# A change to a kernel

A Trainium2 kernel in raw Bass. Each change is traced through the code before it is run; then its result is given, and at the end why.

## The inputs

From the reference program:

~~~python
kernel_name = 'mk_seq_postln_d1_jaxref_r8_0a2040'
~~~

The reference program's inputs, by name, type and shape:

~~~text
L0_attn_x: float32 [8, 512, 128]
L0_attn_wq: float32 [128, 128]
L0_attn_w_down: float32 [128, 64]
L0_attn_wk_up: float32 [64, 128]
L0_attn_wv_up: float32 [64, 128]
L0_attn_wo: float32 [128, 128]
L0_ffn_norm_weight: float32 [128]
L0_ffn_router_w: float32 [8, 128]
L0_ffn_sw1: float32 [128, 512]
L0_ffn_sb1: float32 [512]
L0_ffn_sw2: float32 [512, 128]
L0_ffn_sb2: float32 [128]
L0_ffn_ew1: float32 [8, 128, 512]
L0_ffn_eb1: float32 [8, 512]
L0_ffn_ew2: float32 [8, 512, 128]
L0_ffn_eb2: float32 [8, 128]
~~~

## The kernel

This version passes the check below. Parts that the changes do not touch are left out, as marked.

~~~python
from contextlib import ExitStack
import numpy as np
import concourse.bass as bass
from concourse import mybir
F32 = mybir.dt.float32
BF16 = mybir.dt.bfloat16
F32R = mybir.dt.float32r
U32 = mybir.dt.uint32
ACT = mybir.ActivationFunctionType
ALU = mybir.AluOpType
AXIS_X = mybir.AxisListType.X
P = 128
N_HEAD = 16
PAGE = 32
ROPE_THETA = 10000.0
TOPK = 2
LN_EPS = 1e-5
RMS_EPS = 1e-8
TOPK_EPS = 1e-6
HALF = 64
PARTS = 3
TERMS = [(0, 1), (1, 0), (0, 0), (2, 0), (0, 2), (1, 1)]
COPIES = [[slice(0, 5, 2), slice(1, 6, 4), slice(3, 4)], [slice(1, 4), slice(0, 6, 5), slice(4, 5)]]
MASK_BIG = -1.0e38
class Engine:
    def __init__(self, engine):
        self.engine, self.past = engine, {}
    def wait_ge(self, sem, value):
        if value > self.past.get(sem.name, 0):
            self.past[sem.name] = value
            self.engine.wait_ge(sem, value)
def due(starts, step, offset=0):
    of = lambda b: offset if isinstance(offset, int) else offset[max(0, b + 3 - len(starts))]
    return [b for b, first in starts.items() if first + of(b) == step]
def build(nc, x, xT_in, wq2, w_downT, wkv_up, wo, norm_weight, router_wT, sw1, sw2, sb2, b1T_in,
          ew1, ew2, eb2, rope_cos, rope_sin, stack_rows, identb_in, ident_in,
          before_in, prior_in, region_in, thresholds_in, upto_in, tile_index_in, token_in, out):
    B, T, E = x.shape
    L = w_downT.shape[0]
    D = E // N_HEAD
    NE, _, H = ew1.shape
    assert E == P and D == 8 and T == 512
    QT = T // P
    NT = B * QT
    HT = H // P
    NP = N_HEAD // 2
    GH = 4
    NG = N_HEAD // GH
    PPB = P // PAGE
    N_MASK = QT * (PPB - 1)
    ROWS_CONST = PARTS + N_MASK
    ROW_TERM = PARTS
    ROW_MASK = ROW_TERM + D * len(TERMS)
    DEPTH = ROW_MASK + N_MASK
    assert DEPTH <= HALF
    SCALE = 1.0 / float(np.sqrt(D))
    VW = 32
    PAIR = 2 * D
    SLOTS = 10
    LAG = 34
    NSTACK = 3
    FT = 2 * P
    ROWS = NT * P + FT
    N_TILES = NT * P * TOPK // FT + NE - 1
    MAX_E_TILES = NT * P // FT
    NPROB = 12
    N_SHARED = NT // 2
    FINAL = [(b, b + 2) for b in range(0, B - 2, 2)] + [(B - 2, B - 1), (B - 1, B)]
    ROW_W = E + 4
    GROUPS = B * NG
    PER_B = NG * SLOTS
    PER_H = PER_B // 2
    STEPS = GROUPS * SLOTS + LAG + 10
    PROJECT = [{b: PER_B * b - (63 if b else 51) for b in range(B)}, {b: PER_B * b - (63 if b else 90) for b in range(B)}]
    FOLD = PROJECT[1][0] + 6
    FIRST = FOLD
    LOADS = [{b: PER_B * b - (23 if b else 32) for b in range(B)}, {b: PER_B * b - (23 if b else 51) for b in range(B)}]
    TOKENS = {b: PER_B * b + 64 for b in range(B)}
    WEIGHTS = {f: PER_B * 7 + (4 if f < 3 else 24 if f in (3, NE) else 44) for f in range(NE + 1)}
    MAXIMA = {(b, half): PER_B * b + PER_H * (half + 1) for b in range(B) for half in range(2)}
    VALUES = {b: PER_B * b + 12 for b in range(B)}
    FINISH = {b: PER_B * (b + 2) for b in range(B)}
    SPLIT = {f: STEPS + 7 * f + (2 if f else -6) for f in range(NE + 1)}
    SHARED = {m: STEPS + 7 * m for m in range(N_SHARED)}
    PLAIN, COS, SWAPPED, SIN = (0, 12), (2, 14), (2, 15), (4, 17)
    ROPE, HIGH, REST1, MID, LOW, STORE = (5, 19), (8, 23), (10, 25), (11, 26), (12, 27), (18, 38)
    HEADS, SHARES_OF = ((4, 4, 0), (6, 6, 1)), (8, 8, 2)
    ATTN_T, ATTN_T_OUT, WO, ADD = (14, 14, 5), (16, 16, 6), (24, 24, 12), (26, 26, 13)
    STATS, AGGR, NORM, XN = ((27, 27, 14), (28, 28, 14)), (30, 30, 15), (46, 46, 16), (55, 55, 17)
    XN_T, XN_T_OUT, XN_LO = (66, 60, 40), (68, 61, 41), (84, 66, 43)
    ROUTER, GATE, TOKEN = (76, 66, 47), (77, 67, 48), (73, 62, 45)
    SIGMOID, ABOVE, EQUAL = ((83, 68, 49), (84, 68, 49)), (85, 69, 50), (86, 69, 50)
    TIES, SUM, ORDER, CHOOSE = (87, 70, 51), (89, 70, 51), (90, 71, 52), (91, 71, 52)
    PICK, SHARES, RANK = ((92, 72, 53), (93, 72, 53)), ((94, 73, 54), (95, 73, 54)), (96, 74, 55)
    AHEAD, ROWS_OF, ROW, META = (98, 75, 56), ((102, 76, 57), (103, 76, 57)), (104, 77, 58), (105, 77, 58)
    SCATTER = [(106 + 2 * n, 80 + 4 * n, 59 + 2 * n) for n in range(TOPK * QT)]
    PLAN = FINISH[B - 1] + META[2] + 1
    LAST = SHARED[N_SHARED - 1] + 10
# ... lines 99 to 139 left out
    with ctx:
        def sb(name, shape, dt=F32, side="left"):
            return ctx.enter_context(nc.sbuf_tensor(name, shape, dt, side=side))
        def sem(name):
            return ctx.enter_context(nc.semaphore(name))
        psum = ctx.enter_context(nc.psum_tensor("psum", [P, 8, 512], F32))
        EXP_BANKS, MAX_BANKS, PV_BANK, MISC_BANKS = (0, 1, 2), (3, 4), 5, (6, 7)
        x_tok = sb("x_tok", [P, NT, E])
        ident = sb("ident", [P, P])
# ... lines 149 to 166 left out
        minus_half = sb("minus_half", [P, 2 * QT])
        before = sb("before", [P, NE, NE], BF16)
        W = H + HT * E
        Q_WORDS = K_WORDS = NP * T // 2
        S_WORDS = Q_WORDS + K_WORDS
        recycled = sb("recycled", [P, max(2 * S_WORDS, (NE + 1) * W)])
        w_sb = recycled[:, 0:(NE + 1) * W].rearrange("p (f w) -> p f w", w=W)
        FIRST_FFNS = S_WORDS // W
# ... lines 175 to 197 left out
        def asb(name, shape, dt=F32):
            return att.enter_context(nc.sbuf_tensor(name, shape, dt))
# ... lines 200 to 206 left out
        V_BLOCK = GH * VW + PAIR
# ... lines 208 to 242 left out
        f_stats = sb("f_stats", [P, 2, QT, 6])
        f_moments = sb("f_moments", [P, NT, 2])
        f_rstd = sb("f_rstd", [P, NT])
        f_shift = sb("f_shift", [P, NT])
        y_pair = recycled[:, 0:B * TOPK * QT * E].rearrange("p (b k q e) -> p b k q e", b=B, k=TOPK, q=QT)
        scr_qk = nc.dram_tensor("scr_qk", [B, 2, 2, len(TERMS), HALF, T], BF16, kind="Internal").ap()
        xs_dram = nc.dram_tensor("xs_dram", [NE * ROWS + FT, ROW_W], F32, kind="Internal").ap()
        ys_dram = nc.dram_tensor("ys_dram", [TOPK * NT * P + 3 * FT, E], F32, kind="Internal").ap()
        scr_m = nc.dram_tensor("scr_m", [B, 2, PARTS * N_HEAD // 2, T], BF16, kind="Internal").ap()
# ... lines 252 to 270 left out
        s_route, s_rows = sem("route"), sem("rows")
        s_scatter = [sem(f"scatter{i}") for i in range(3)]
        s_whi, s_wlo = sem("w_hi"), sem("w_lo")
        s_plan, s_table = sem("plan"), sem("table")
        s_regend, s_pad, s_padtile, s_token = sem("region_end"), sem("pad"), sem("pad_tile"), sem("token")
        s_spill = sem("spill")
        s_xs = [sem(f"xs_in{i}") for i in range(3)]
        s_ys = [sem(f"ys_out{i}") for i in range(3)]
        s_turn, s_xhi, s_xlo, s_w1, s_w2 = (sem(n) for n in ("x_turned", "x_hi", "x_lo", "w1", "w2"))
        s_hid, s_g, s_o, s_y = sem("hid"), sem("g"), sem("o"), sem("y")
        s_meta, s_ready = sem("y_meta"), sem("y_ready")
        s_bias, s_ysum, s_comb = sem("bias"), sem("y_sum"), sem("combined")
        s_yin = [sem(f"y_in{b}") for b in range(B)]
        s_fvar, s_frstd, s_final, s_out = sem("f_var"), sem("f_rstd"), sem("final"), sem("out")
        pe, act, dve, pool, sp = (Engine(e) for e in (nc.tensor, nc.scalar, nc.vector, nc.gpsimd, nc.sync))
        N_LATE = 16 * 14
        N_ROWS = 16 * 6
        N_STORE = 16 * 2 * PARTS
        def pool_did(*key):
            return s_pool, pooled[key] + 1
        def first_did(job, s):
            return s_first, 4 * (1 - s) + ("rope", "rest1", "mid", "low").index(job) + 1
        def spare_bank(key):
            return psum[:, MISC_BANKS[spare[key] % 2], :]
        def full(key):
            return s_full[spare[key] % 2], spare[key] // 2 + 1
        def freed(key):
            return s_free[spare[key] % 2], spare[key] // 2 + 1
        def bank_before(key):
            return s_free[spare[key] % 2], spare[key] // 2
        def load_of(b, half):
            return 16 * (6, 4)[half] * (b // NSTACK + 1)
        def maxima_of(b, half):
            return 32 * (2 * (b // NSTACK) + half + 1)
        def probs_at(G, s):
            return (G * SLOTS + s) % NPROB
        PV_PIECES = [(0, 0, 2 * P), (0, 2 * P, T), (1, P, 5 * P // 2), (1, 5 * P // 2, T), (3, 3 * P, T), (2, 2 * P, T)]
        def pv_of_slot(G, s):
            return 6 * G + (2 if s < GH else 5 if s < 2 * GH else 6)
        def exp_plan(g, s):
            if s < GH:
                return [(g * GH + (s ^ 1), 0, 0)]
            if s < 2 * GH:
                return [(g * GH + (s - GH ^ 1), 1, 0), (g * GH + (s - GH ^ 1), 3, 3 * P)]
            return [(g * GH + (2 * GH + 1 - s) + 2 * i, 2, 2 * P * i) for i in range(2)]
        def max_plan(g, s):
            if s < GH:
                return [(g * GH + s, 3, 0)]
            if s < 2 * GH:
                return [(g * GH + s - GH, 2, 0), (g * GH + s - GH, 0, 3 * P)]
            return [(g * GH + (s - 2 * GH) + 2 * i, 1, 2 * P * i) for i in range(2)]
        def scores_at(step):
            return (*divmod(step - LAG, SLOTS), *divmod(step, SLOTS))
        pair_of = lambda m: slice(2 * m, 2 * m + 2)
        rows_of = lambda dram, first: dram[bass.ds(first, FT), :].rearrange("(j p) e -> p j e", p=P)
        def after_attention(engine):
            engine.wait_ge(*full(("rank", B - 1)))
            engine.wait_ge(*freed(("router", B - 1)))
            engine.wait_ge(s_rows, B)
            engine.wait_ge(*pool_did("xn_lo", B - 1))
            engine.wait_ge(s_outT, GROUPS // 2)
        def sync_program():
            dma = nc.sync.dma_start
            def load_xT(b):
                dma(xT[b % NSTACK][:, :], xT_in[b]).then_inc(s_xT[b % NSTACK], 16)
            def place_rows(i):
                bf = lambda s, first, n: (stack_rows[s, first:first + n, :].bitcast(BF16).unsqueeze(1)
                                          .broadcast_to([n, NP, T]))
                for hp in range(2):
                    r = HALF * hp
                    dma(k_stack[i][r:r + PARTS, :, :], bf(1, 0, PARTS)).then_inc(s_rows_in[i], 16)
                    dma(k_stack[i][r + ROW_MASK:r + DEPTH, :, :], bf(1, PARTS, N_MASK)).then_inc(s_rows_in[i], 16)
                    dma(q_stack[i][r + ROW_MASK:r + DEPTH, :, :], bf(0, PARTS, N_MASK)).then_inc(s_rows_in[i], 16)
            def load_first_rows(b):
                i = b % NSTACK
                if b >= NSTACK:
                    sp.wait_ge(s_exp_full, PER_B * (b - NSTACK + 1))
                for hp in range(2):
                    dma(q_stack[i][HALF * hp:HALF * hp + PARTS, :, :],
                        stack_rows[0, 0:PARTS, :].bitcast(BF16).unsqueeze(1).broadcast_to([PARTS, NP, T])
                        ).then_inc(s_stack[0][i], 16)
            def load_stack(b, s, half):
                i = b % NSTACK
                heads = slice(half * NP // 2, (half + 1) * NP // 2)
                sp.wait_ge(s_store[s], N_STORE * (b + 1))
                for hp in range(2):
                    r = HALF * hp + ROW_TERM
                    dma((q_stack, k_stack)[s][i][r:r + D * len(TERMS), heads, :],
                        scr_qk[b, s, hp].rearrange("n (d j) t -> (n d) j t", d=D)[:, heads, :]
                        ).then_inc(s_stack[half][i], 16)
            def load_weights(f):
                w1, w2 = (sw1, sw2) if f == 0 else (ew1[f - 1], ew2[f - 1])
                dma(w_sb[:, f, 0:H], w1).then_inc(s_weights, 16)
                dma(w_sb[:, f, H:W].rearrange("p (t o) -> p t o", o=E),
                    w2.rearrange("(t p) o -> p t o", p=P)).then_inc(s_weights, 16)
# ... lines 366 to 374 left out
            for step in range(FIRST, LAST):
                for b, half in due(MAXIMA, step, 3):
                    sp.wait_ge(*freed(("maxima", b, half)))
                    dma(scr_m[b, half], mT[half][:, :]).then_inc(s_mst[half], 16)
                    sp.wait_ge(s_mst[half], 16 * (b + 1))
                    sp.wait_ge(s_max, PER_B * b + PER_H * (half + 1))
                    for hp in range(2):
                        dma(q_stack[b % NSTACK][HALF * hp:HALF * hp + PARTS, 4 * half:4 * half + 4, :],
                            scr_m[b, half].rearrange("(c j h) t -> h c j t", c=PARTS, h=2)[hp]
                            ).then_inc(s_mld[b % NSTACK], 16)
                for s in range(2):
                    for b in due(PROJECT[s], step, STORE[s]):
                        for c, job in enumerate(("high", "mid", "low")):
                            if c == 0:
                                sp.wait_ge(s_high[s], b + 1)
                            else:
                                sp.wait_ge(*pool_did(job, b, s) if b else first_did(job, s))
                            for hp in range(2):
                                rows = slice(HALF * hp, HALF * (hp + 1))
# ... lines 394 to 403 left out
                for b in due(VALUES, step, 2):
                    if b + NSTACK < B:
                        sp.wait_ge(*full(("values", b)))
                        load_xT(b + NSTACK)
                if step == LOADS[0][0] + 1:
                    place_rows(1)
                    load_xT(2)
                if step == PER_H + 5:
                    dma(ident[:, :], ident_in).then_inc(s_late, 16)
                    for dst, src in ((wo_sb[:, :], wo), (nw_col[:, :], norm_weight.rearrange("(p a) -> p a", a=1)),
                                     (rwT_raw[:, :], router_wT), (b1T[:, :], b1T_in),
# ... lines 415 to 427 left out
                for f, first in WEIGHTS.items():
                    if step == first:
                        sp.wait_ge(s_exp_full, PER_B * (B - 1 if FIRST_FFNS <= f < 2 * FIRST_FFNS else B - 2))
                        load_weights(f)
            sp.wait_ge(s_padtile, 1)
            dma(rows_of(xs_dram, NE * ROWS), pad[:, :, :]).then_inc(s_pad, 16)
            sp.wait_ge(s_regend, 1)
            for e_ in range(NE):
                first = nc.sync.value_load(region_end[0:1, e_:e_ + 1], min_val=0, max_val=NE * ROWS - FT)
                dma(rows_of(xs_dram, first), pad[:, :, :]).then_inc(s_pad, 16)
            after_attention(sp)
            for u in range(N_TILES):
                sp.wait_ge(s_table, 1)
                row = nc.sync.value_load(table[0:1, 1, u:u + 1], min_val=0, max_val=NE * ROWS)
                sp.wait_ge(s_pad, 16 * (NE + 1))
                for i in range(3):
                    sp.wait_ge(s_scatter[i], 16 * TOPK * QT * len(range(i, B, 3)))
                sp.wait_ge(s_turn, u - 2)
                sp.wait_ge(s_meta, 5 * (u - 2))
                dma(x_in[u % 3][:, :, :], rows_of(xs_dram, row)).then_inc(s_xs[u % 3], 16)
            for r in range(3):
                sp.wait_ge(s_ys[r], 16 * 2 * len(range(r, N_TILES, 3)))
            sp.wait_ge(s_o, N_SHARED + N_TILES)
            sp.wait_ge(s_w2, N_TILES)
            sp.wait_ge(s_wlo, NE + 1)
            for b in range(B):
                for k in range(TOPK):
                    first = k * NT * P + b * T
                    dma(y_pair[:, b, k, :, :],
                        ys_dram[first:first + T, :].rearrange("(q p) e -> p q e", p=P)).then_inc(s_yin[b], 16)
            out_v = out.rearrange("b (q p) e -> b p q e", p=P)
            for b in range(B):
                sp.wait_ge(s_final, QT * (b + 1))
                dma(out_v[b], x_tok[:, b * QT:(b + 1) * QT, :]).then_inc(s_out, 16)
            sp.wait_ge(s_out, 16 * B)
        def tensor_program():
            mm, turn = nc.tensor.matmul, nc.tensor.transpose
            def exp_scores(G, s, i):
                b, g = divmod(G, NG)
                n = G * SLOTS + s
                plan = exp_plan(g, s)
                if i < len(plan):
                    h, kt, at = plan[i]
                    j, hp = divmod(h, 2)
                    rows = slice(HALF * hp, HALF * hp + DEPTH)
# ... lines 473 to 514 left out
            def hidden(n, w, xh, xl):
                for i in range(2):
                    bank = psum[:, (2 * n + i) % 4, :]
                    pe.wait_ge(s_g, 2 * (n - 2) + i + 1)
                    for c in range(2):
                        at = slice((2 * i + c) * P, (2 * i + c + 1) * P)
                        dst = bank[:, c * FT:(c + 1) * FT]
                        mm(dst, w[:, 0, at], xh, start=True, stop=False)
                        mm(dst, w[:, 0, at], xl, start=False, stop=False)
                        ins = mm(dst, w[:, 1, at], xh, start=False, stop=True)
                    ins.then_inc(s_hid, 1)
            def project_out(n, w2):
                bank = psum[:, 4 + n % 2, :]
                pe.wait_ge(s_g, 2 * n + 2)
                pe.wait_ge(s_y, n - 1)
                for j in range(2):
                    for t4 in range(HT):
                        ins = mm(bank[:, j * P:(j + 1) * P], g_f[n % 2][:, t4, j * P:(j + 1) * P], w2[:, t4, :],
                                 start=(t4 == 0), stop=(t4 == HT - 1))
                ins.then_inc(s_o, 1)
# ... lines 535 to 646 left out
            for i in range(-1, N_TILES + 1):
                if i + 1 < N_TILES:
                    u = i + 1
                    bank = psum[:, 6 + u % 2, :]
                    pe.wait_ge(s_xs[u % 3], 16 * (u // 3 + 1))
                    pe.wait_ge(s_xlo, u - 1)
                    turn(bank[:, 0:P], x_in[u % 3][:, 0, 0:E], ident[:, :])
                    turn(bank[:, P:2 * P], x_in[u % 3][:, 1, 0:E], ident[:, :]).then_inc(s_turn, 1)
                if 0 <= i < N_TILES:
                    pe.wait_ge(s_xlo, i + 1)
                    pe.wait_ge(s_w1, i + 1)
                    hidden(N_SHARED + i, w1_cur[i % 2], x_hi[i % 2][:, :], x_lo[i % 2][:, :])
                if 0 <= i - 1:
                    pe.wait_ge(s_w2, i)
                    project_out(N_SHARED + i - 1, w2_cur[(i - 1) % 2])
        def scalar_program():
            activate = nc.scalar.activation
            def relu(n, bias):
                for t4 in range(HT):
                    k, c = divmod(t4, 2)
                    act.wait_ge(s_hid, 2 * n + k + 1)
                    act.wait_ge(s_o, n - 1)
                    ins = activate(g_f[n % 2][:, t4, :], psum[:, (2 * n + k) % 4, c * FT:(c + 1) * FT],
                                   ACT.Relu, bias=bias(t4))
                    if c == 1:
                        ins.then_inc(s_g, 1)
            for step in range(FIRST, LAST):
                X, sx, M, s = scores_at(step)
# ... lines 675 to 681 left out
                if sx == 4 and 1 <= X <= GROUPS and X % 2 == 0:
                    b, a = divmod(X // 2 - 1, 2)
                    act.wait_ge(s_pv, 6 * X)
                    if b >= 1:
                        act.wait_ge(*full(("heads", b - 1, 1)))
                    activate(outT[:, a, :], psum[:, PV_BANK, :], ACT.Copy).then_inc(s_outT, 1)
                for b, half in due(MAXIMA, step, 3):
                    act.wait_ge(*full(("maxima", b, half)))
# ... lines 690 to 704 left out
                for s_ in range(2):
                    for b in due(PROJECT[s_], step, SIN[s_]):
                        if b == 0:
                            continue
                        act.wait_ge(*full(("swapped", b, s_)))
                        act.wait_ge(*pool_did("rest1", b - 1, s_) if b != 1 else first_did("rest1", s_))
                        activate(turned[s_][:, :], spare_bank(("swapped", b, s_)), ACT.Copy
                                 ).then_inc(freed(("swapped", b, s_))[0], 1)
                    for b in due(PROJECT[s_], step, HIGH[s_]):
                        act.wait_ge(*pool_did("rope", b, s_) if b else first_did("rope", s_))
                        act.wait_ge(s_store[s_], N_STORE * b)
                        activate(parts[s_][:, 0, :], turned[s_][:, :], ACT.Copy).then_inc(s_high[s_], 1)
                for b in due(FINISH, step, ATTN_T_OUT):
                    act.wait_ge(*full(("attnT", b)))
                    if b >= 1:
                        act.wait_ge(*full(("wo", b - 1)))
                    activate(attnT[:, :], spare_bank(("attnT", b)), ACT.Copy).then_inc(freed(("attnT", b))[0], 1)
                for b in due(FINISH, step, XN_T_OUT):
                    act.wait_ge(*full(("xnT", b)))
# ... lines 724 to 728 left out
                for b in due(FINISH, step, TOKEN):
                    act.wait_ge(s_late, N_LATE)
                    act.wait_ge(s_scatter[b % 3], 16 * TOPK * QT * (b // 3))
                    activate(xn[b % 3][:, :, E + 1], token[:, b * QT:(b + 1) * QT], ACT.Copy).then_inc(s_token, 1)
                for b in due(FINISH, step, GATE):
                    act.wait_ge(*full(("router", b)))
# ... lines 735 to 739 left out
                for f in due(SPLIT, step):
# ... lines 741 to 745 left out
                    for s_ in range(2):
                        act.wait_ge(s_store[s_], N_STORE * B)
                    activate(w1_split[:, f, 0, :], w_sb[:, f, 0:H], ACT.Copy, scale=nw_col[:, 0:1]).then_inc(s_whi, 1)
                for m in due(SHARED, step, 1):
                    relu(m, lambda t4: b1T[:, t4:t4 + 1])
            after_attention(act)
            act.wait_ge(s_table, 1)
            for i in range(-1, N_TILES):
                if i + 1 < N_TILES:
                    u = i + 1
                    act.wait_ge(s_turn, u + 1)
                    act.wait_ge(s_hid, 2 * (N_SHARED + u - 1))
                    activate(x_hi[u % 2][:, :], psum[:, 6 + u % 2, 0:FT], ACT.Copy).then_inc(s_xhi, 1)
                if 0 <= i:
                    expert = nc.scalar.value_load(table[0:1, 0, i:i + 1], min_val=0, max_val=NE - 1)
                    relu(N_SHARED + i, lambda t4: b1T[:, bass.ds((expert + 1) * HT + t4, 1)])
            for b in range(B):
                act.wait_ge(s_frstd, 2 * [first <= b < last for first, last in FINAL].index(True) + 2)
                for t in range(b * QT, (b + 1) * QT):
                    activate(x_tok[:, t, :], x_tok[:, t, :], ACT.Identity, bias=f_shift[:, t:t + 1],
                             scale=f_rstd[:, t:t + 1]).then_inc(s_final, 1)
        def vector_program():
            v = nc.vector
            def plan_tiles():
                dve.wait_ge(*pool_did("xn_lo", B - 1))
                dve.wait_ge(s_outT, GROUPS // 2)
                dve.wait_ge(*freed(("rank", B - 1)))
                v.tensor_copy(region_end[:, :], filled[:, :]).then_inc(s_regend, 1)
                v.tensor_tensor(cum[:, :], filled[:, :], region[:, :], ALU.subtract).then_inc(s_plan, 1)
                dve.wait_ge(s_plan, 1)
                v.tensor_tensor(over[:, :, :], cum[:, :].unsqueeze(2).broadcast_to([P, NE, MAX_E_TILES]),
                                thresholds[:, :, :], ALU.is_gt).then_inc(s_plan, 1)
                dve.wait_ge(s_plan, 2)
                v.tensor_reduce(n_tiles[:, :], over[:, :, :], AXIS_X, ALU.add).then_inc(s_plan, 1)
                dve.wait_ge(s_plan, 3)
                v.tensor_tensor(cum_all[:, :, :], n_tiles[:, :].unsqueeze(1).broadcast_to([P, NE, NE]),
                                upto[:, :, :], ALU.mult).then_inc(s_plan, 1)
                dve.wait_ge(s_plan, 4)
                v.tensor_reduce(cum[:, :], cum_all[:, :, :], AXIS_X, ALU.add).then_inc(s_plan, 1)
                per_tile = lambda a: a[:, :].unsqueeze(1).broadcast_to([P, N_TILES, NE])
                dve.wait_ge(s_plan, 5)
                v.tensor_tensor(passed[:, :, :], tile_index[:, :, :], per_tile(cum), ALU.is_ge).then_inc(s_plan, 1)
                dve.wait_ge(s_plan, 6)
                v.tensor_tensor(passed_n[:, :, :], passed[:, :, :], per_tile(n_tiles), ALU.mult).then_inc(s_plan, 1)
                dve.wait_ge(s_plan, 7)
                v.tensor_reduce(t_before[:, :], passed_n[:, :, :], AXIS_X, ALU.add).then_inc(s_plan, 1)
                v.tensor_reduce(t_expert[:, :], passed[:, :, :], AXIS_X, ALU.add).then_inc(s_plan, 1)
                dve.wait_ge(s_plan, 9)
                v.tensor_tensor(t_before[:, :], tile_index[:, :, 0], t_before[:, :], ALU.subtract).then_inc(s_plan, 1)
                v.tensor_scalar(t_row[:, :], t_expert[:, :], float(ROWS), None, ALU.mult).then_inc(s_plan, 1)
                dve.wait_ge(s_plan, 11)
                v.scalar_tensor_tensor(out=t_row[:, :], in0=t_before[:, :], scalar=float(FT), in1=t_row[:, :],
                                       op0=ALU.mult, op1=ALU.add).then_inc(s_plan, 1)
                v.tensor_scalar(table[:, 0, :], t_expert[:, :], float(NE - 1), None, ALU.min).then_inc(s_plan, 1)
                dve.wait_ge(s_plan, 12)
                v.tensor_scalar(table[:, 1, :], t_row[:, :], float(NE * ROWS), None, ALU.min).then_inc(s_table, 1)
            for step in range(FIRST, LAST):
                if step == FINISH[0] - 4:
# ... lines 804 to 832 left out
                for b, half in due(MAXIMA, step):
# ... lines 834 to 840 left out
                    if b or half:
                        dve.wait_ge(*full(("maxima", b, 0) if half else ("maxima", b - 1, 1)))
                    v.tensor_copy(part(0), m).then_inc(s_mneg, 1)
                    dve.wait_ge(s_mneg, at + 2)
                    v.tensor_tensor(m_rest[:, :, :], m, part(0), ALU.subtract).then_inc(s_mneg, 1)
                    dve.wait_ge(s_mneg, at + 3)
                    v.tensor_copy(part(1), m_rest[:, :, :]).then_inc(s_mneg, 1)
# ... lines 848 to 977 left out
                for b in due(FINISH, step, ROW):
                    dve.wait_ge(s_route, 19 * b + 18)
                    v.tensor_reduce(row_f[:, :, :], picked[:, TOPK:, :, :], AXIS_X, ALU.add).then_inc(s_route, 1)
                for b in due(FINISH, step, META):
                    dve.wait_ge(s_route, 19 * b + 19)
# ... lines 983 to 992 left out
                for m in due(SHARED, step, 9):
                    dve.wait_ge(s_o, m + 1)
                    dve.wait_ge(*pool_did("xn", m // 2))
                    v.tensor_tensor(x_tok[:, pair_of(m), :],
                                    psum[:, 4 + m % 2, 0:FT].rearrange("p (j e) -> p j e", j=2),
                                    x_tok[:, pair_of(m), :], ALU.add).then_inc(s_y, 1)
                if step == PLAN:
                    plan_tiles()
# ... lines 1001 to 1003 left out
            for i in range(-1, N_TILES + 2):
                if i + 1 < N_TILES:
                    u = i + 1
                    expert[u] = v.value_load(table[0:1, 0, u:u + 1], min_val=0, max_val=NE - 1)
                    dve.wait_ge(s_hid, 2 * (N_SHARED + u - 1))
                    v.tensor_copy(w1_cur[u % 2][:, :, :],
                                  w1_split[:, bass.ds(expert[u] + 1, 1), :, :].squeeze(1)).then_inc(s_w1, 1)
                if 0 <= i - 2:
# ... lines 1012 to 1014 left out
                    v.tensor_tensor(y_out[u % 3][:, :, :],
                                    psum[:, 4 + n % 2, 0:FT].rearrange("p (j e) -> p j e", j=2),
                                    b2_rows[:, bass.ds(expert[u] + 1, 1), :].broadcast_to([P, 2, E]), ALU.add
                                    ).then_inc(s_y, 1)
                if i + 1 < N_TILES:
                    u = i + 1
                    dve.wait_ge(s_xhi, u + 1)
                    dve.wait_ge(s_hid, 2 * (N_SHARED + u - 1))
                    v.tensor_tensor(x_lo[u % 2][:, :], psum[:, 6 + u % 2, 0:FT], x_hi[u % 2][:, :].bitcast(F32),
                                    ALU.subtract).then_inc(s_xlo, 1)
                if 0 <= i - 2:
                    u, n = i - 2, N_SHARED + i - 2
                    dve.wait_ge(s_y, n + 1)
                    v.tensor_tensor(y_out[u % 3][:, :, :], y_out[u % 3][:, :, :],
                                    y_share[u % 3][:, :].unsqueeze(2).broadcast_to([P, 2, E]), ALU.mult
                                    ).then_inc(s_ready, 1)
                if 0 <= i < N_TILES:
                    u = i
                    dve.wait_ge(s_o, N_SHARED + u - 1)
                    v.tensor_copy(w2_cur[u % 2][:, :, :],
                                  w_sb[:, bass.ds(expert[u] + 1, 1), H:W].squeeze(1)
# ... lines 1036 to 1044 left out
                    dve.wait_ge(s_ys[u % 3], 16 * 2 * (u // 3))
                    v.scalar_tensor_tensor(out=y_row_f[:, :], in0=second[:, :], scalar=float(NT * P),
                                           in1=x_meta(1), op0=ALU.mult, op1=ALU.add).then_inc(s_meta, 1)
                    v.tensor_tensor(y_share[u % 3][:, :], second[:, :], x_meta(3), ALU.mult).then_inc(s_meta, 1)
                    dve.wait_ge(s_meta, 5 * u + 2)
                    dve.wait_ge(s_spill, 1)
                    v.tensor_tensor(y_row[u % 3][:, :], y_row_f[:, :], spill[:, u % 3, :], ALU.min
                                    ).then_inc(s_meta, 1)
                    dve.wait_ge(s_meta, 5 * u + 3)
                    v.tensor_tensor(y_share[u % 3][:, :], y_share[u % 3][:, :], x_meta(2), ALU.add
                                    ).then_inc(s_meta, 1)
            tiles_of = lambda b: slice(b * QT, (b + 1) * QT)
            for i in range(B + 1):
                if i < B:
                    dve.wait_ge(s_bias, i + 1)
                    dve.wait_ge(s_ysum, i + 1)
                    v.tensor_tensor(x_tok[:, tiles_of(i), :], x_tok[:, tiles_of(i), :], y_pair[:, i, 0, :, :],
                                    ALU.add).then_inc(s_comb, 1)
                if 0 <= i - 1:
                    b = i - 1
                    dve.wait_ge(s_comb, 9 * b + 1)
                    for j in range(QT):
                        v.bn_stats(f_stats[:, b % 2, j, :], x_tok[:, b * QT + j, :]).then_inc(s_comb, 1)
                    dve.wait_ge(s_comb, 9 * b + 5 + (i < B))
                    for j in range(QT):
                        v.bn_aggr(f_moments[:, b * QT + j, :], f_stats[:, b % 2, j, :]).then_inc(s_comb, 1)
                    dve.wait_ge(s_comb, 9 * b + 9 + (i < B))
                    v.tensor_scalar(f_rstd[:, tiles_of(b)], f_moments[:, tiles_of(b), 1], LN_EPS, None, ALU.add)
                    v.tensor_scalar(f_shift[:, tiles_of(b)], f_moments[:, tiles_of(b), 0], -1.0, None, ALU.mult
                                    ).then_inc(s_fvar, 1)
        def gpsimd_program():
            g = nc.gpsimd
            for i in range(2):
                pool.wait_ge(s_pool, 2 * i)
                g.memset(v_aug[i][:, :, :], 0.0).then_inc(s_pool, 1)
                pool.wait_ge(s_pool, 2 * i + 1)
                g.memset(v_of[i][:, :, :, :, D:D + 1], 1.0).then_inc(s_pool, 1)
            pool.wait_ge(s_pool, 4)
            g.memset(minus_half[:, :], -0.5).then_inc(s_pool, 1)
            for step in range(FIRST, LAST):
                for s_ in range(2):
                    for b in due(PROJECT[s_], step, ROPE[s_]):
# ... lines 1087 to 1090 left out
                        pool.wait_ge(s_rope_in, 32)
                        g.tensor_tensor(turned[s_][:, :], turned[s_][:, :], sin_sb[:, :], ALU.mult).then_inc(s_pool, 1)
                    for b in due(PROJECT[s_], step, ROPE[s_]):
                        if b == 0:
                            continue
                        pool.wait_ge(s_pool, pooled["rope", b, s_])
                        pool.wait_ge(*freed(("plain", b, s_)))
                        g.tensor_tensor(turned[s_][:, :], turned[s_][:, :], raw[s_][:, :], ALU.add).then_inc(s_pool, 1)
                    for b in due(PROJECT[s_], step, REST1[s_]):
                        if b == 0:
# ... lines 1101 to 1116 left out
                for b in due(FINISH, step, NORM):
# ... lines 1118 to 1121 left out
                    pool.wait_ge(s_mom, 2 * QT * (b + 1))
                    g.tensor_scalar(rstd[:, :], var, LN_EPS, None, ALU.add).then_inc(s_pool, 1)
                    pool.wait_ge(s_pool, pooled["norm", b, 1])
                    g.tensor_tensor(rstd[:, :], rstd[:, :], minus_half[:, 0:QT], ALU.pow).then_inc(s_pool, 1)
                    for j in range(QT):
                        pool.wait_ge(s_pool, pooled["norm", b, 2 + j])
                        g.tensor_scalar(x_tok[:, b * QT + j, :], x_tok[:, b * QT + j, :], moments[:, j, 0:1],
                                        rstd[:, j:j + 1], ALU.subtract, ALU.mult).then_inc(s_pool, 1)
                    pool.wait_ge(s_pool, pooled["norm", b, 2 + QT])
                    g.tensor_tensor(rms[:, :], rstd[:, :], rstd[:, :], ALU.mult).then_inc(s_pool, 1)
                    pool.wait_ge(s_pool, pooled["norm", b, 3 + QT])
                    g.tensor_tensor(rms[:, :], rms[:, :], var, ALU.mult).then_inc(s_pool, 1)
                    pool.wait_ge(s_pool, pooled["norm", b, 4 + QT])
                    g.tensor_scalar(rms[:, :], rms[:, :], RMS_EPS, None, ALU.add).then_inc(s_pool, 1)
                    pool.wait_ge(s_pool, pooled["norm", b, 5 + QT])
                    g.tensor_tensor(rms[:, :], rms[:, :], minus_half[:, 0:QT], ALU.pow).then_inc(s_pool, 1)
                for b in due(FINISH, step, XN):
                    pool.wait_ge(s_pool, pooled["xn", b])
                    pool.wait_ge(s_scatter[b % 3], 16 * TOPK * QT * (b // 3))
                    g.tensor_tensor(xn[b % 3][:, :, 0:E], x_tok[:, b * QT:(b + 1) * QT, :],
                                    rms[:, :].unsqueeze(2).broadcast_to([P, QT, E]), ALU.mult).then_inc(s_pool, 1)
                for b in due(FINISH, step, XN_LO):
                    flat = lambda a: a[:, b * QT:(b + 1) * QT, :].rearrange("p q t -> p (q t)")
# ... lines 1145 to 1148 left out
                for n in range(TOPK * QT):
                    for b in due(FINISH, step, SCATTER[n]):
# ... lines 1151 to 1153 left out
                        if B - 3 <= b < B - 1:
                            ended = sum(1 for first in SHARED.values() if first + 9 < step)
                            if ended:
                                pool.wait_ge(s_y, ended)
                        g.indirect_dma_start(
                            xs_dram, bass.IndirectOffsetOnAxis(row_of[:, k, b * QT + j:b * QT + j + 1], 0),
                            xn[b % 3][:, j, :], None).then_inc(s_scatter[b % 3], 16)
            for u in range(N_TILES):
                pool.wait_ge(s_ready, u + 1)
                pool.wait_ge(s_meta, 5 * u + 5)
                for j in range(2):
                    g.indirect_dma_start(ys_dram, bass.IndirectOffsetOnAxis(y_row[u % 3][:, j:j + 1], 0),
                                         y_out[u % 3][:, j, :], None).then_inc(s_ys[u % 3], 16)
                if u < B:
                    pool.wait_ge(s_pool, len(pooled))
                    pool.wait_ge(s_bias, u)
                    pool.wait_ge(s_y, N_SHARED)
                    g.tensor_tensor(x_tok[:, u * QT:(u + 1) * QT, :], x_tok[:, u * QT:(u + 1) * QT, :],
                                    b2_rows[:, 0:1, :].broadcast_to([P, QT, E]), ALU.add).then_inc(s_bias, 1)
            def sum_rows(b):
                pool.wait_ge(s_yin[b], 16 * TOPK)
                g.tensor_tensor(y_pair[:, b, 0, :, :], y_pair[:, b, 0, :, :], y_pair[:, b, 1, :, :], ALU.add
                                ).then_inc(s_ysum, 1)
            summed = 0
            for n, (first, last) in enumerate(FINAL):
                for b in range(summed, min(last + 3, B)):
                    sum_rows(b)
                summed = min(last + 3, B)
                of = slice(first * QT, last * QT)
                pool.wait_ge(s_fvar, last)
                pool.wait_ge(s_frstd, 2 * n)
                g.tensor_tensor(f_rstd[:, of], f_rstd[:, of], minus_half[:, 0:(last - first) * QT], ALU.pow
                                ).then_inc(s_frstd, 1)
                pool.wait_ge(s_frstd, 2 * n + 1)
                g.tensor_tensor(f_shift[:, of], f_shift[:, of], f_rstd[:, of], ALU.mult).then_inc(s_frstd, 1)
        sync_program()
        tensor_program()
        scalar_program()
        vector_program()
        gpsimd_program()
_INS = ["L0_attn_x", "L0_attn_xT", "L0_attn_wq2", "L0_attn_w_downT", "L0_attn_wkv_up", "L0_attn_wo",
        "L0_ffn_norm_weight", "L0_ffn_router_wT", "L0_ffn_sw1", "L0_ffn_sw2", "L0_ffn_sb2", "L0_ffn_b1T",
        "L0_ffn_ew1", "L0_ffn_ew2", "L0_ffn_eb2"]
def columns(E):
    pair, half, d = np.meshgrid(np.arange(N_HEAD // 2), np.arange(2), np.arange(E // N_HEAD), indexing="ij")
    return (pair * 2 * (E // N_HEAD) + half * (E // N_HEAD) + d).transpose(1, 2, 0).ravel()
def laid_out(inputs):
    x, wq, wk, wo = (inputs[f"L0_attn_{n}"] for n in ("x", "wq", "wk_up", "wo"))
    E = x.shape[2]
# ... lines 1203 to 1214 left out
def shape_constants(T, E, n_expert, n_token):
    D = E // N_HEAD
# ... lines 1217 to 1244 left out
def kernel(**inputs):
# ... lines 1246 to 1251 left out
    def give(name, a):
        a = _np.ascontiguousarray(a)
        arrays[name] = a
        args.append(nc.dram_tensor(name, a.shape, _mybir.dt.from_np(a.dtype), kind="ExternalInput").ap())
# ... lines 1256 to 1258 left out
    B, T, E = inputs["L0_attn_x"].shape
    for i, a in enumerate(shape_constants(T, E, inputs["L0_ffn_ew1"].shape[0], B * T)):
        give(f"const_{i}", a)
    args.append(nc.dram_tensor("out", (B, T, E), F32, kind="ExternalOutput").ap())
# ... lines 1263 to 1266 left out
~~~

## The check

Each version is built for the chip and then run in the instruction-level simulator with its race detector on. The run must end, and the outputs must be finite and agree with the reference within bounds. A version can fail by a data race, a semaphore race, a deadlock, NaN or inf, wrong values, a read of memory that it has not written, or a refusal by the build. The simulator fills memory that was never written with NaN and refuses most reads of bytes that still belong to an earlier tile.

## Change 1, to the kernel above

~~~diff
--- before.py
+++ after.py
@@ -65,7 +65,6 @@
     MAX_E_TILES = NT * P // FT
     NPROB = 12
     N_SHARED = NT // 2
-    FINAL = [(b, b + 2) for b in range(0, B - 2, 2)] + [(B - 2, B - 1), (B - 1, B)]
     ROW_W = E + 4
     GROUPS = B * NG
     PER_B = NG * SLOTS
@@ -280,8 +279,8 @@
         s_hid, s_g, s_o, s_y = sem("hid"), sem("g"), sem("o"), sem("y")
         s_meta, s_ready = sem("y_meta"), sem("y_ready")
         s_bias, s_ysum, s_comb = sem("bias"), sem("y_sum"), sem("combined")
-        s_yin = [sem(f"y_in{b}") for b in range(B)]
-        s_fvar, s_frstd, s_final, s_out = sem("f_var"), sem("f_rstd"), sem("final"), sem("out")
+        s_yin = [[sem(f"y_in{b}_{k}") for k in range(TOPK)] for b in range(B)]
+        s_fvar, s_frstd, s_final, s_final_v, s_out = (sem(n) for n in ("f_var", "f_rstd", "final", "final_v", "out"))
         pe, act, dve, pool, sp = (Engine(e) for e in (nc.tensor, nc.scalar, nc.vector, nc.gpsimd, nc.sync))
         N_LATE = 16 * 14
         N_ROWS = 16 * 6
@@ -323,6 +322,11 @@
             return (*divmod(step - LAG, SLOTS), *divmod(step, SLOTS))
         pair_of = lambda m: slice(2 * m, 2 * m + 2)
         rows_of = lambda dram, first: dram[bass.ds(first, FT), :].rearrange("(j p) e -> p j e", p=P)
+        ACT_TILES = QT // 2
+        def ended_tiles(b):
+            return QT * (b + 1) if b < B - 1 else QT * (B - 1) + ACT_TILES
+        def final_bank(b):
+            return psum[:, (6, 7, 0, 1, 2, 3, 4, 5)[b], :]
         def after_attention(engine):
             engine.wait_ge(*full(("rank", B - 1)))
             engine.wait_ge(*freed(("router", B - 1)))
@@ -454,10 +458,12 @@
                 for k in range(TOPK):
                     first = k * NT * P + b * T
                     dma(y_pair[:, b, k, :, :],
-                        ys_dram[first:first + T, :].rearrange("(q p) e -> p q e", p=P)).then_inc(s_yin[b], 16)
+                        ys_dram[first:first + T, :].rearrange("(q p) e -> p q e", p=P)).then_inc(s_yin[b][k], 16)
             out_v = out.rearrange("b (q p) e -> b p q e", p=P)
             for b in range(B):
-                sp.wait_ge(s_final, QT * (b + 1))
+                sp.wait_ge(s_final, ended_tiles(b))
+                if b == B - 1:
+                    sp.wait_ge(s_final_v, QT - ACT_TILES)
                 dma(out_v[b], x_tok[:, b * QT:(b + 1) * QT, :]).then_inc(s_out, 16)
             sp.wait_ge(s_out, 16 * B)
         def tensor_program():
@@ -659,6 +665,22 @@
                 if 0 <= i - 1:
                     pe.wait_ge(s_w2, i)
                     project_out(N_SHARED + i - 1, w2_cur[(i - 1) % 2])
+            flat = lambda a: a.rearrange("p q e -> p (q e)")
+            for b in range(B):
+                pe.wait_ge(s_xlo, N_TILES)
+                pe.wait_ge(s_bias, B)
+                if b >= 2:
+                    pe.wait_ge(s_g, 2 * (N_SHARED + N_TILES))
+                if b >= 6:
+                    pe.wait_ge(s_y, N_SHARED + N_TILES)
+                mm(final_bank(b), ident[:, :], flat(x_tok[:, b * QT:(b + 1) * QT, :]), start=True, stop=False,
+                   skip_group_check=True)
+            for b in range(B):
+                for k in range(TOPK):
+                    pe.wait_ge(s_yin[b][k], 16)
+                    ins = mm(final_bank(b), ident[:, :], flat(y_pair[:, b, k, :, :]), start=False,
+                             stop=(k == TOPK - 1), skip_group_check=True)
+                ins.then_inc(s_ysum, 1)
         def scalar_program():
             activate = nc.scalar.activation
             def relu(n, bias):
@@ -760,10 +782,11 @@
                     expert = nc.scalar.value_load(table[0:1, 0, i:i + 1], min_val=0, max_val=NE - 1)
                     relu(N_SHARED + i, lambda t4: b1T[:, bass.ds((expert + 1) * HT + t4, 1)])
             for b in range(B):
-                act.wait_ge(s_frstd, 2 * [first <= b < last for first, last in FINAL].index(True) + 2)
-                for t in range(b * QT, (b + 1) * QT):
-                    activate(x_tok[:, t, :], x_tok[:, t, :], ACT.Identity, bias=f_shift[:, t:t + 1],
-                             scale=f_rstd[:, t:t + 1]).then_inc(s_final, 1)
+                act.wait_ge(s_frstd, 2 * b + 2)
+                for j in range(QT if b < B - 1 else ACT_TILES):
+                    t = b * QT + j
+                    activate(x_tok[:, t, :], final_bank(b)[:, j * E:(j + 1) * E], ACT.Identity,
+                             bias=f_shift[:, t:t + 1], scale=f_rstd[:, t:t + 1]).then_inc(s_final, 1)
         def vector_program():
             v = nc.vector
             def plan_tiles():
@@ -1054,24 +1077,24 @@
                     v.tensor_tensor(y_share[u % 3][:, :], y_share[u % 3][:, :], x_meta(2), ALU.add
                                     ).then_inc(s_meta, 1)
             tiles_of = lambda b: slice(b * QT, (b + 1) * QT)
-            for i in range(B + 1):
-                if i < B:
-                    dve.wait_ge(s_bias, i + 1)
-                    dve.wait_ge(s_ysum, i + 1)
-                    v.tensor_tensor(x_tok[:, tiles_of(i), :], x_tok[:, tiles_of(i), :], y_pair[:, i, 0, :, :],
-                                    ALU.add).then_inc(s_comb, 1)
-                if 0 <= i - 1:
-                    b = i - 1
-                    dve.wait_ge(s_comb, 9 * b + 1)
-                    for j in range(QT):
-                        v.bn_stats(f_stats[:, b % 2, j, :], x_tok[:, b * QT + j, :]).then_inc(s_comb, 1)
-                    dve.wait_ge(s_comb, 9 * b + 5 + (i < B))
-                    for j in range(QT):
-                        v.bn_aggr(f_moments[:, b * QT + j, :], f_stats[:, b % 2, j, :]).then_inc(s_comb, 1)
-                    dve.wait_ge(s_comb, 9 * b + 9 + (i < B))
-                    v.tensor_scalar(f_rstd[:, tiles_of(b)], f_moments[:, tiles_of(b), 1], LN_EPS, None, ALU.add)
-                    v.tensor_scalar(f_shift[:, tiles_of(b)], f_moments[:, tiles_of(b), 0], -1.0, None, ALU.mult
-                                    ).then_inc(s_fvar, 1)
+            for b in range(B):
+                dve.wait_ge(s_ysum, b + 1)
+                if b >= 2:
+                    dve.wait_ge(s_comb, 8 * (b - 1))
+                for j in range(QT):
+                    v.bn_stats(f_stats[:, b % 2, j, :], final_bank(b)[:, j * E:(j + 1) * E]).then_inc(s_comb, 1)
+                dve.wait_ge(s_comb, 8 * b + 4)
+                for j in range(QT):
+                    v.bn_aggr(f_moments[:, b * QT + j, :], f_stats[:, b % 2, j, :]).then_inc(s_comb, 1)
+                dve.wait_ge(s_comb, 8 * b + 8)
+                v.tensor_scalar(f_rstd[:, tiles_of(b)], f_moments[:, tiles_of(b), 1], LN_EPS, None, ALU.add)
+                v.tensor_scalar(f_shift[:, tiles_of(b)], f_moments[:, tiles_of(b), 0], -1.0, None, ALU.mult
+                                ).then_inc(s_fvar, 1)
+            for j in range(ACT_TILES, QT):
+                t = (B - 1) * QT + j
+                dve.wait_ge(s_frstd, 2 * B - 1)
+                v.tensor_scalar(x_tok[:, t, :], final_bank(B - 1)[:, j * E:(j + 1) * E], f_moments[:, t, 0:1],
+                                f_rstd[:, t:t + 1], ALU.subtract, ALU.mult).then_inc(s_final_v, 1)
         def gpsimd_program():
             g = nc.gpsimd
             for i in range(2):
@@ -1170,21 +1193,11 @@
                     pool.wait_ge(s_y, N_SHARED)
                     g.tensor_tensor(x_tok[:, u * QT:(u + 1) * QT, :], x_tok[:, u * QT:(u + 1) * QT, :],
                                     b2_rows[:, 0:1, :].broadcast_to([P, QT, E]), ALU.add).then_inc(s_bias, 1)
-            def sum_rows(b):
-                pool.wait_ge(s_yin[b], 16 * TOPK)
-                g.tensor_tensor(y_pair[:, b, 0, :, :], y_pair[:, b, 0, :, :], y_pair[:, b, 1, :, :], ALU.add
-                                ).then_inc(s_ysum, 1)
-            summed = 0
-            for n, (first, last) in enumerate(FINAL):
-                for b in range(summed, min(last + 3, B)):
-                    sum_rows(b)
-                summed = min(last + 3, B)
-                of = slice(first * QT, last * QT)
-                pool.wait_ge(s_fvar, last)
-                pool.wait_ge(s_frstd, 2 * n)
-                g.tensor_tensor(f_rstd[:, of], f_rstd[:, of], minus_half[:, 0:(last - first) * QT], ALU.pow
-                                ).then_inc(s_frstd, 1)
-                pool.wait_ge(s_frstd, 2 * n + 1)
+            for b in range(B):
+                of = slice(b * QT, (b + 1) * QT)
+                pool.wait_ge(s_fvar, b + 1)
+                g.tensor_tensor(f_rstd[:, of], f_rstd[:, of], minus_half[:, 0:QT], ALU.pow).then_inc(s_frstd, 1)
+                pool.wait_ge(s_frstd, 2 * b + 1)
                 g.tensor_tensor(f_shift[:, of], f_shift[:, of], f_rstd[:, of], ALU.mult).then_inc(s_frstd, 1)
         sync_program()
         tensor_program()
~~~

### Trace

1. Hunks, in order.
   - `FINAL` is removed.
   - `s_yin` becomes 8×2 semaphores and `s_final_v` is added.
   - `ACT_TILES` (2), `ended_tiles` and `final_bank` (banks 6,7,0,1,2,3,4,5) are added.
   - SP increments `s_yin[b][k]` and waits on `ended_tiles` and `s_final_v`.
   - PE gains 8 opening and 16 closing identity matmuls; the last closing one of each batch increments `s_ysum`.
   - ACT reads `final_bank(b)` and writes `x_tok`.
   - DVE drops its add, runs statistics from PSUM, and finishes two tiles of the last batch.
   - Pool drops `sum_rows` and handles one batch per pow/multiply pair.

2. Sizes. `final_bank` has eight entries, and `WEIGHTS` uses `PER_B * 7`, so B = 8 is taken. Then QT = 4, NT = 32, N_SHARED = 16. One batch row is 4·128 = 512 fp32, exactly one 2 KiB bank.

3. Operand legality. `ident`, `x_tok` and `recycled` are made by `sb` with its default F32, and `y_pair` is a view of `recycled`. `flat` turns [128,4,128] into [128,512], contiguous. Both matmul operands are in SBUF and the output is in PSUM. `ident` is symmetric, so lhsT.T @ rhs copies rhs. `ident` is loaded by DMA and `turn` already uses it in the tile loop. Pool gets no PSUM operand. DVE `bn_stats` and `tensor_scalar` each have one PSUM tensor input, and the pointer scalars are both F32.

4. Can an opening matmul overwrite a bank still being read?
   - b = 0,1 use banks 6,7. PE waits `s_xlo >= N_TILES`. DVE's `x_lo` was preceded by `dve.wait_ge(s_xhi, u + 1)`, so ACT's last read is covered too.
   - b = 2..5 use banks 0..3. `relu` reads them and increments `s_g` twice per n, so 2·(16 + N_TILES) covers every read.
   - b = 6,7 use banks 4,5. The reader is the DVE add that increments `s_y`, 16 + N_TILES in all. The later in-place multiply reads `y_out`, not PSUM.

   Earlier PE writes to these banks are in issue order, as the PSUM page of the Trainium skill states for matmuls.

5. Does `x_tok` hold its final addends at the opening matmul? Pool adds the bias in trips u = 0..7 and increments `s_bias`. Each trip first waits `s_y >= N_SHARED`, hence after the shared adds. PE waits `s_bias >= 8`, which orders all of it. Pool reaches trip 7 without needing any new PE instruction, so there is no cycle.

6. Accumulation. Each group is start=True, then k = 0 start=False, then k = 1 stop=True. The eight groups are open together, but each owns a whole bank. No `first_mm` of another group falls in the same zero region, and the set bits give x + y0 + y1. The removed DVE and Pool adds are thereby replaced.

7. Arrival of `y_pair`. One DMA increments `s_yin[b][k]` by 16 and PE waits for 16, the full completion count with one transfer per semaphore. SP issues only after `s_ys`, `s_o`, `s_w2` and `s_wlo`. `s_o` reaches 16 + N_TILES in PE's preceding loop, ahead of the new blocking waits. SP does not hold PE back in a cycle.

8. DVE counts. Batch 0 adds 4 to reach 4, then 4 to reach 8. The waits are 4 and 8. Batch 3 waits 16 before reusing `f_stats` slot 1, which is the end of batch 1; then 28 and 32. Batch 7 waits 48, 60 and 64. The removed 9-per-batch numbering has no surviving wait. `s_ysum >= b + 1` comes after the stop matmul. Matmuls complete in program order, so the opening read of `x_tok` is complete too.

9. Pool lost `pool.wait_ge(s_frstd, 2 * n)` before pow. Can a later wait be met by other increments? For b = 3, the pow increments to 7 and the multiply, waiting for 7, increments to 8. Pow(4) touches columns 16..19, the multiply columns 12..15, so no data is shared. The chain for pow(4) to mislead ACT's wait for 8 would require its increment to precede multiply(3)'s. On one Pool queue the skill describes strict FIFO per core, with completion joined over all eight cores; each core therefore finishes multiply(3) before pow(4), and the joined completions keep that order. The earlier `sum_rows` calls had the same shape on `s_ysum`. Closed.

10. ACT. Batch b waits 2b + 2, which is after multiply(b), and reads `f_rstd`, `f_shift` and `final_bank(b)`. Its `x_tok` write follows PE's read through ysum, fvar and frstd. `s_final` totals 7·4 + 2 = 30. `ended_tiles` gives 4, 8, .., 28, 30. `s_final_v` gets 2 increments and SP waits for 2. All counts are reachable.

11. Last batch on DVE. The wait is `s_frstd >= 15`. Sixteen cannot come before pow(7), so 15 means pow(7) is done. `f_moments` was settled by `s_comb >= 64`. Tiles 30 and 31 are written by DVE, 28 and 29 by ACT, so the outputs are disjoint. The value (x − mean)·rstd equals x·rstd + shift.

12. Do ACT and DVE meet in one bank? Both read bank 5 for b = 7: ACT columns 0..255 after `s_frstd` 16, DVE columns 256..511 after 15. Nothing orders these reads. The Trainium skill's PSUM page says simultaneous reads of one bank × quadrant by ScalarE and VectorE raise a collision on silicon. In memory terms they are read against read at disjoint bytes, so neither can change the other's value under a byte-overlap race test. Whether the simulator's check counts two reads as a bank conflict is not shown. This stays an open risk. In batches 0..6, ACT on bank b runs beside DVE statistics of a later batch, a different bank, because DVE finished with b before `s_fvar`.

13. Values and names. `x_tok`, `ys_dram` rows and `ident` are finite, so 0 × value adds nothing. `FINAL` has no remaining printed use. Nine net semaphores are added; the full total is partly left out, but the printed names are far below 256.

14. Weighing. Every ordering, count and bank handover closes. The riskiest new access is the opening matmul into reused banks, closed by the waits on `s_xlo`, `s_g` and `s_y`. The one remaining fault candidate is the shared read of bank 5, which would appear as B if two reads are counted. A pass is the likelier forecast.

Verdict before the run: it passes the check (chance of passing: 69 in 100).

### Result

The version failed with a data race.

~~~text
PsumBankConflict: PSUM bank conflict (core 0): Activation READ(psum) and the earlier DVE READ(psum) both use PSUM bank 5, partitions 0-31, and nothing orders them: the earlier instruction is DVE instruction #1237 and engine Activation is only synchronized with DVE instructions through #1235.
Prior Instruction I-12104 : DVE TensorScalarPtr out=[dt.float32@x_tok_set+3968:[[4096, 128], [1, 128]]] in=[dt.float32@psum_set+2944:[[4096, 128], [1, 128]], dt.float32@f_moments_set+62:[[64, 128], [1, 1]], dt.float32@f_rstd_set+31:[[32, 128], [1, 1]]] op0=AluOpType.subtract reverse0=False op1=AluOpType.mult reverse1=False apply_transpose=False is_tensor_scalar_addr=False is_scalar_tensor_tensor=False is_tensor_tensor_scan=False negate_second_output=False  update:S[final_v]++1
Current Instruction I-8602 : ACT Activation wait:S[f_rstd]>=16 out=[dt.float32@x_tok_set+3584:[[4096, 128], [1, 128]]] in=[dt.float32@psum_set+2560:[[4096, 128], [1, 128]], dt.float32@f_shift_set+28:[[32, 128], [1, 1]], dt.float32@f_rstd_set+28:[[32, 128], [1, 1]], 0] func=ActivationFunctionType.Identity  update:S[final]++1
~~~

## Trying a fix

Step 12 found it: the DVE instruction #1237 (`psum_set+2944`, tile 31) and the ACT read (`psum_set+2560`, tile 28) share bank 5 unordered. ACT must wait for both `s_final_v` increments before its last batch.

~~~diff
--- before.py
+++ after.py
@@ -784,4 +784,6 @@
             for b in range(B):
                 act.wait_ge(s_frstd, 2 * b + 2)
+                if b == B - 1:
+                    act.wait_ge(s_final_v, QT - ACT_TILES)
                 for j in range(QT if b < B - 1 else ACT_TILES):
                     t = b * QT + j
~~~

Count 2 covers both DVE finishing reads, so ACT reads bank 5 only afterwards. DVE waits only for `s_frstd` 15, which needs nothing from ACT's finishing loop, so no cycle arises. Both increments of `s_final_v` are counted, and totals stay 30 and 2. Earlier batches finish statistics before `s_fvar`. The remaining risk is a fault that the stopped run hid, perhaps in the final stores; it looks small. Chance of passing: 92 in 100.

The patched version passed the check.

The run confirms that two counts of `s_final_v` order the last batch's reads of bank 5; the patched version was not run on a chip. The patch cures the fault. It gives up the overlap of the two engines' finishing reads in the last batch, but keeps the split of tiles. The mirrored wait, DVE on `s_final` before its two tiles, would also order them; no run tested it.

## Why change 1 failed

The deciding rule is on the Trainium skill's PSUM page: two engines conflict by bank and 32-partition quadrant, reads against reads and disjoint columns included. It measured `PSUM_COLLISION` and mostly wrong data for overlapping ScalarE and VectorE reads, so on a chip the error and wrong outputs are to be expected if these overlapped in time. Before the change, statistics and final activations read `x_tok` in SBUF, so no PSUM bank was shared there.

The trace in hindsight. Step 12 found the exact pair: "Both read bank 5 for b = 7", with "Nothing orders these reads". It even cited the page's rule. It kept the pair only as "an open risk", because two reads at disjoint bytes cannot change each other under "a byte-overlap race test"; nothing printed says that the checker is limited to such a test, and on the chip the reads can spoil each other's data. The rule, with the waits 15 and 16, showed a hazard on the chip before the run; that the checker reports it as well is known from the message.

Step 14 then said "Every ordering, count and bank handover closes", which contradicts step 12's unordered pair. The patched version supplies the order that step 12 found missing.

Step 9's conclusion holds by Pool's in-order queue and the joined completions. The recounts in steps 8, 10 and 13 hold: waits of 48, 60 and 64 for batch 7, 30 increments of `s_final`, and nine net semaphores.

To carry over. When a change lets two of TensorE, ScalarE and VectorE access one PSUM bank, look for an order, by a wait or a chain of waits, between their accesses per bank and 32-partition quadrant; reads on both sides and disjoint columns do not excuse its absence.
